# A change to a kernel

A Trainium2 kernel in Tile. Each change is traced through the code before it is run; then its result is given, and at the end why.

## The inputs

From the reference program:

~~~python
kernel_name = 'mk_seq_postln_d1_jaxref_r8_d602ba'
_drawn_inputs = setup_inputs
def setup_inputs(seed: int=0):
    np.random.seed(seed)
    _w = jnp.asarray
    def _L0_attn_setup():
        import jax, jax.numpy as jnp
        import numpy as np
        DIM = 128
        N_HEADS = 16
        B, T = (2, 256)
        key = jax.random.key(seed)
        ks = jax.random.split(key, 9)
        s = 1.0 / np.sqrt(DIM)
        return {'x': jax.random.normal(ks[0], (B, T, DIM), dtype=jnp.float32), 'Wq': jax.random.normal(ks[1], (DIM, DIM), dtype=jnp.float32) * s, 'bq': jnp.zeros((DIM,), dtype=jnp.float32), 'Wk': jax.random.normal(ks[2], (DIM, DIM), dtype=jnp.float32) * s, 'bk': jnp.zeros((DIM,), dtype=jnp.float32), 'Wv': jax.random.normal(ks[3], (DIM, DIM), dtype=jnp.float32) * s, 'bv': jnp.zeros((DIM,), dtype=jnp.float32), 'Wo': jax.random.normal(ks[4], (DIM, DIM), dtype=jnp.float32) * s, 'bo': jnp.zeros((DIM,), dtype=jnp.float32)}
    _L0_attn_in = _L0_attn_setup()
    def _L0_ffn_setup():
        import jax, jax.numpy as jnp
        import numpy as np
        B, S, D, E, F = (2, 128, 128, 14, 256)
        key = jax.random.key(seed)
        k0, k1, k2, k3 = jax.random.split(key, 4)
        h = jax.random.normal(k0, (B, S, D), jnp.float32)
        gate_w = jax.random.normal(k1, (E, D), jnp.float32) * 0.02
        w1 = jax.random.normal(k2, (E, D, F), jnp.float32) * (1.0 / np.sqrt(D).astype(np.float32))
        b1 = jnp.zeros((E, F), jnp.float32)
        w2 = jax.random.normal(k3, (E, F, D), jnp.float32) * (1.0 / np.sqrt(F).astype(np.float32))
        b2 = jnp.zeros((E, D), jnp.float32)
        return {'h': h, 'gate_w': gate_w, 'w1': w1, 'b1': b1, 'w2': w2, 'b2': b2}
    _L0_ffn_in = _L0_ffn_setup()
    _d = {'L0_attn_x': _L0_attn_in['x'], 'L0_attn_Wq': _L0_attn_in['Wq'], 'L0_attn_bq': _L0_attn_in['bq'], 'L0_attn_Wk': _L0_attn_in['Wk'], 'L0_attn_bk': _L0_attn_in['bk'], 'L0_attn_Wv': _L0_attn_in['Wv'], 'L0_attn_bv': _L0_attn_in['bv'], 'L0_attn_Wo': _L0_attn_in['Wo'], 'L0_attn_bo': _L0_attn_in['bo'], 'L0_ffn_gate_w': _L0_ffn_in['gate_w'], 'L0_ffn_w1': _L0_ffn_in['w1'], 'L0_ffn_b1': _L0_ffn_in['b1'], 'L0_ffn_w2': _L0_ffn_in['w2'], 'L0_ffn_b2': _L0_ffn_in['b2']}
    _x0 = _d['L0_attn_x']
    _d['L0_attn_x'] = jax.random.normal(jax.random.fold_in(jax.random.key(seed), 1), (8, 512, 128), dtype=_x0.dtype)
    del _x0
    return _d
def setup_inputs(seed=0):
    import zlib
    import numpy as np
    out = dict(_drawn_inputs(seed))
    spreads = {'L0_attn_bq': (0.0, 0.63),
     'L0_attn_bk': (0.0, 0.8),
     'L0_attn_bv': (0.0, 0.1),
     'L0_attn_bo': (0.0, 0.1),
     'L0_ffn_b1': (0.0, 0.348),
     'L0_ffn_b2': (0.0, 0.1)}
    factors = {}
    for name, (base, spread) in spreads.items():
        noise = np.random.default_rng([zlib.crc32(name.encode()), seed]).standard_normal(out[name].shape)
        drawn = base * np.exp(spread * noise) if base else spread * noise
        out[name] = jnp.asarray(drawn.astype(out[name].dtype))
    for name, factor in factors.items():
        out[name] = (out[name] * factor).astype(out[name].dtype)
    return out
~~~

## The kernel

This version passes the check below. Parts that the changes do not touch are left out, as marked.

~~~python
from contextlib import ExitStack
import concourse.bass as bass
import concourse.tile as tile
from concourse import mybir
from concourse.masks import make_identity
from concourse._compat import with_exitstack
FP = mybir.dt.float32
AF = mybir.ActivationFunctionType
ALU = mybir.AluOpType
AX = mybir.AxisListType
BF = mybir.dt.bfloat16
I32 = mybir.dt.int32
P = 128
HEADS = 16
HD = 8
HS = 32
GH = P // HS
NG = HEADS // GH
PC = 3
KR = PC * PC * HD
KS = KR + PC
RING = 6
LAG = 12
LN_EPS = 1e-5
CLIP = 100.0
NEG = -1.0e30
LOWEST = -3.0e38
BIG = 1.0e6
ROUND = 12582912.0
SB = 2
# ... lines 31 to 49 left out
):
    nc = tc.nc
    B, T, D = x.shape
    E, _, F = w1.shape
    NQ = T // P
    NT = B * NQ
    NFC = F // P
    SCALE = 1.0 / float(D) ** 0.5
    N = B * T
    CAP = N + SB * P
    PW = D + 2
    WW = F + NFC * D + NFC
    BT = SB * P
    EARLY = -(-(2 * (B - 2) * T - E * (BT - 1)) // BT)
    TILES = (2 * N - EARLY * BT + E * (P - 1)) // P
    PAIRS = (TILES - E) // 2
    SINGLES = TILES - 2 * PAIRS
    BLOCKS = [(0, n, SB) for n in range(EARLY)]
# ... lines 68 to 70 left out
    NBLK = len(BLOCKS)
    NU = B * NG
    const = ctx.enter_context(tc.tile_pool(name="const", bufs=1))
    x_v = x.rearrange("b (t p) d -> p (b t) d", p=P)
    out_v = out.rearrange("b (t p) d -> p (b t) d", p=P)
    wnat = const.tile([P, 4, D], FP, tag="wnat", name="wnat")
    for i, w in enumerate((wq, wk, wv, wo)):
        nc.scalar.dma_start(wnat[:, i, :], w)
    x_sb = const.tile([P, NT, D], FP, tag="x_sb", name="x_sb")
    for b in range(B):
        nc.sync.dma_start(x_sb[:, b * NQ : (b + 1) * NQ, :], x_v[:, b * NQ : (b + 1) * NQ, :])
    ident = const.tile([P, P], FP, tag="ident", name="ident")
    make_identity(nc, ident)
    bias_q = const.tile([P, 1], FP, tag="bias_q", name="bias_q")
    bias_k = const.tile([P, 1], FP, tag="bias_k", name="bias_k")
# ... lines 86 to 90 left out
    bv_bc = const.tile([P, D], FP, tag="bv_bc", name="bv_bc")
    bo_bc = const.tile([P, D], FP, tag="bo_bc", name="bo_bc")
    nc.scalar.dma_start(bv_bc, bv.partition_broadcast(P))
    nc.scalar.dma_start(bo_bc, bo.partition_broadcast(P))
    gate_nat = const.tile([E, D], FP, tag="gate_nat", name="gate_nat")
    nc.scalar.dma_start(gate_nat, gate_w)
    b1_nat = const.tile([E * NFC, P], FP, tag="b1_nat", name="b1_nat")
    nc.scalar.dma_start(b1_nat, b1.rearrange("e (c f) -> (e c) f", f=P))
    b2_blk = const.tile([P, NQ, D], FP, tag="b2_blk", name="b2_blk")
# ... lines 100 to 102 left out
    causal_bf = const.tile([P, 2, P], BF, tag="causal_bf", name="causal_bf")
# ... lines 104 to 113 left out
    ident_bf = const.tile([P, P], BF, tag="ident_bf", name="ident_bf")
    make_identity(nc, ident_bf)
    rank = const.tile([P, E], FP, tag="rank", name="rank")
    for e in range(E):
        nc.gpsimd.memset(rank[:, e : e + 1], float(E - e))
    before_bf = const.tile([P, P], BF, tag="before_bf", name="before_bf")
# ... lines 120 to 129 left out
    ones_bf = const.tile([P, P], BF, tag="ones_bf", name="ones_bf")
    nc.gpsimd.memset(ones_bf, 1.0)
    ones = const.tile([P, P], FP, tag="ones", name="ones")
    nc.gpsimd.memset(ones, 1.0)
    power = const.tile([P, NQ], FP, tag="power", name="power")
    nc.gpsimd.memset(power, -0.5)
    def counting(name, shape, pattern, base, mult):
        raw = const.tile([P] + shape, I32, tag=f"{name}_i", name=f"{name}_i")
        nc.gpsimd.iota(raw, pattern=pattern, base=base, channel_multiplier=mult)
        dst = const.tile([P] + shape, FP, tag=name, name=name)
        nc.vector.tensor_copy(dst, raw)
        return dst
    row = counting("row", [1], [[0, 1]], 0, 1)
    base_e = counting("base_e", [E], [[CAP, E]], 0, 0)
    base_w = counting("base_w", [E], [[WW, E]], 0, 0)
    ids = counting("ids", [2, NT], [[N, 2], [P, NT]], 0, 1)
    place = const.tile([P, E], FP, tag="place", name="place")
    nc.vector.tensor_copy(place, base_e)
    wqT = const.tile([P, D], FP, tag="wqT", name="wqT")
    wkT = const.tile([P, D], FP, tag="wkT", name="wkT")
    DE = D + E
    wvX = const.tile([P, DE], FP, tag="wvX", name="wvX")
    woX = const.tile([P, DE], FP, tag="woX", name="woX")
    wvT, woT = wvX[:, 0:D], woX[:, 0:D]
    gate_sum = const.tile([P, E], FP, tag="gate_sum", name="gate_sum")
    gate_bias = const.tile([P, E], FP, tag="gate_bias", name="gate_bias")
    gateT = wvX[:, D:]
    b1T = const.tile([P, E * NFC], FP, tag="b1T", name="b1T")
    v_aug, qr, kr = [], [], []
    for i in range(2):
        va = const.tile([P, NQ, HEADS, HS], FP, tag=f"v_aug{i}", name=f"v_aug{i}")
# ... lines 161 to 163 left out
    minus = const.tile([PC, GH, T], BF, tag="minus", name="minus")
    nc.vector.memset(minus, -1.0)
    ring = const.tile([P, RING, 2, GH, T], BF, tag="ring", name="ring")
    for i in range(RING):
        at = (i - NU % RING) % RING
        qr.append(ring[0:KS, at, 0])
        kr.append(ring[0:KS, at, 1])
        nc.scalar.dma_start(kr[i][KR:KS], minus)
    WR = ring.rearrange("p i s j t -> p (i s j t)").bitcast(FP)
    y_sb = const.tile([P, NT, PW], FP, tag="y_sb", name="y_sb")
    nc.gpsimd.tensor_copy(y_sb[:, :, D + 1], ids[:, 0, :])
    stats = const.tile([P, NT, 2], FP, tag="stats", name="stats")
    w_all = const.tile([P, NT, HS], FP, tag="w_all", name="w_all")
    nc.gpsimd.memset(w_all, 0.0)
    def layernorm_stats(pool, src, t):
        st = pool.tile([P, nc.vector.BN_STATS_DIM], FP, tag="bn", name=f"bn_{t}", bufs=4)
        nc.vector.bn_stats(st, src)
        nc.vector.bn_aggr(stats[:, t, :], st)
    def layernorm_scale(pool, c, n):
        ts = slice(c * NQ, (c + 1) * NQ)
        rstd = pool.tile([P, NQ], FP, tag="rstd", name=f"rstd_{n}_{c}")
        shift = pool.tile([P, NQ], FP, tag="shift", name=f"shift_{n}_{c}")
        nc.gpsimd.tensor_scalar(rstd, stats[:, ts, 1], LN_EPS, 1.0, ALU.add, ALU.mult)
        nc.gpsimd.tensor_tensor(rstd, rstd, power, ALU.pow)
        nc.gpsimd.tensor_tensor(shift, stats[:, ts, 0], rstd, ALU.mult)
        nc.gpsimd.tensor_scalar(shift, shift, -1.0, 0.0, ALU.mult, ALU.add)
        return rstd, shift
    dram = ctx.enter_context(tc.tile_pool(name="dram", bufs=1, space=bass.MemoryType.DRAM))
    XS = dram.tile([E * CAP, PW], FP, tag="XS", name="XS")
    OS = dram.tile([2 * N, D], FP, tag="OS", name="OS")
    scatters = {}
    plan = ctx.enter_context(tc.tile_pool(name="plan", bufs=1))
    into = ctx.enter_context(tc.tile_pool(name="into", bufs=6))
    def scatter(key, dst, idx, src, bound):
        inst = nc.gpsimd.indirect_dma_start(
            dst,
            bass.IndirectOffsetOnAxis(ap=idx, axis=0),
            src,
            None,
            bounds_check=bound,
            oob_is_err=False,
        )
        tc.declare_no_dep(inst.ins, group=key, reason="no two of them write the same row")
        tc.add_to_no_dep_group(key, inst.ins)
        scatters.setdefault(key, []).append(inst.ins)
        return inst
    def after_scatters(inst, those):
        for s in those:
            tc.add_manual_dep(
                inst.ins,
                s.name,
                mybir.DependencyInfo(mybir.DependencyClass.Sync, mybir.DependencyReason.DATA),
                reason="reads what they wrote",
            )
    UN = 5
    BSTEP = NG * UN
    with tc.tile_pool(name="work", bufs=2) as work, tc.tile_pool(
        name="scratch", bufs=2, space=bass.MemoryType.DRAM
    ) as scratch, tc.tile_pool(
        name="ps_m", bufs=2, space=bass.MemoryType.PSUM
    ) as ps_m, ExitStack() as inner, tc.manual_schedule():
        probs = inner.enter_context(tc.tile_pool(name="probs", bufs=6))
        ps_u = inner.enter_context(
            tc.tile_pool(name="ps_u", bufs=3, space=bass.MemoryType.PSUM)
        )
        def bank(name, dt=FP):
            return ps_m.tile([P, 2048 // mybir.dt.size(dt)], dt, tag="bank", name=name)
        def unit(name):
            return ps_u.tile([P, 2, T], FP, tag="unit", name=name)
        wt = bank("wt")
        for i in range(4):
            nc.tensor.transpose(wt[:, i * P : (i + 1) * P], wnat[:, i, :], ident)
        for i, dst in enumerate((wqT, wkT)):
            nc.vector.tensor_copy(
                dst.rearrange("p (g d j) -> p g d j", j=GH, d=HD),
                wt[:, i * P : (i + 1) * P].rearrange("p (g j d) -> p g d j", j=GH, d=HD),
            )
        for i, dst in ((2, wvT), (3, woT)):
            nc.vector.tensor_copy(dst, wt[:, i * P : (i + 1) * P])
        gt = bank("gt")
        nc.tensor.transpose(gt[:, 0:E], gate_nat, ident[:E, :E])
        nc.vector.tensor_copy(gateT, gt[:, 0:E])
        bo_t = bank("bo_t")
        nc.tensor.transpose(bo_t[:, 0:P], bv_bc, ident)
        bvT = work.tile([P, T], FP, tag="num", name="bvT")[:, 0:P]
        nc.vector.tensor_copy(bvT, bo_t[:, 0:P])
        nc.tensor.matmul(bo_t[:, P : 2 * P], bvT, woT, start=True, stop=True)
        nc.vector.tensor_tensor(bo_bc, bo_bc, bo_t[:, P : 2 * P], ALU.add)
        nc.tensor.transpose(bo_t[:, 2 * P : 3 * P], bo_bc, ident)
        boT = work.tile([P, T], FP, tag="num", name="boT")[:, 0:P]
        nc.vector.tensor_copy(boT, bo_t[:, 2 * P : 3 * P])
        gp = bank("gp")
        for i, w in enumerate((wnat[:, 3, :], boT, ones)):
            nc.tensor.matmul(gp[:, i * P : i * P + E], w, gateT, start=True, stop=True)
        for i, dst in enumerate((woX[:, D:], gate_bias, gate_sum)):
            nc.vector.tensor_copy(dst, gp[:, i * P : i * P + E])
        bt = bank("bt")
        nc.tensor.transpose(bt[:, 0 : E * NFC], b1_nat, ident[: E * NFC, : E * NFC])
        nc.vector.tensor_copy(b1T, bt[:, 0 : E * NFC])
        jobs = {}
        def at(step, fn, *args):
            jobs.setdefault(step, []).append((fn, args))
        xTs, attns, pieces = {}, {}, {}
        def load_xT(b):
            tp = bank(f"xt_{b}")
            for t in range(NQ):
                nc.tensor.transpose(tp[:, t * P : (t + 1) * P], x_sb[:, b * NQ + t, :], ident)
            xTs[b] = work.tile([P, T], FP, tag="xT", name=f"xT_{b}")
            nc.scalar.copy(xTs[b], tp)
        xgs, lgs = {}, {}
        def wide_bank(name):
            ps = bank(name)
            return ps[:, 0 : 2 * DE].rearrange("p (t w) -> p t w", w=DE)
        def values(b):
            xgs[b] = work.tile([P, NQ, E], FP, tag="xg", name=f"xg_{b}", bufs=4)
            for half in range(2):
                vp = wide_bank(f"v_{b}_{half}")
                ts = slice(2 * half, 2 * half + 2)
                for t in range(2):
                    nc.tensor.matmul(
                        vp[:, t, :],
                        xTs[b][:, (2 * half + t) * P : (2 * half + t + 1) * P],
                        wvX,
                        start=True,
                        stop=True,
                    )
                nc.scalar.copy(
# ... lines 291 to 297 left out
        def split(step, b, w, bias, nm):
            ps = bank(f"{nm}_{b}")
            nc.tensor.matmul(ps, w, xTs[b], start=True, stop=True)
            pc = work.tile([P, PC, T], BF, tag=f"{nm}pc", name=f"{nm}pc_{b}", bufs=1)
            nc.scalar.activation(pc[:, 0, :], ps, AF.Identity, bias=bias)
            rest = work.tile([P, T], FP, tag=f"{nm}rest", name=f"{nm}rest_{b}", bufs=1)
# ... lines 304 to 306 left out
            sc = scratch.tile([NG * HD, PC, GH, T], BF, tag=f"{nm}sc", name=f"{nm}sc_{b}")
            pieces[nm, b] = sc
            def store(cs):
                for c in cs:
                    nc.sync.dma_start(sc[:, c].rearrange("d j t -> d j t"), pc[:, c, :])
            def others():
                nc.scalar.copy(pc[:, 1, :], rest)
                nc.vector.tensor_tensor(pc[:, 2, :], rest, pc[:, 1, :], ALU.subtract)
            if step < 0:
                others()
                store(range(PC))
            else:
                at(step + 1, others)
                at(step + 1, store, (0,))
                at(step + 2, store, (1, 2))
        def load_rows(u):
            b, g = divmod(u, NG)
            q, k = (
                pieces[nm, b][g * HD : (g + 1) * HD].rearrange("d c j t -> d c (j t)")
# ... lines 326 to 339 left out
        def scores(ps, col, u, j, qb, first):
            W = (qb + 1) * P
            nc.tensor.matmul(
                ps[:, col : col + W],
                qr[u % RING][0:KR, j, qb * P : (qb + 1) * P],
                kr[u % RING][0:KR, j, :W],
                start=first,
                stop=False,
                skip_group_check=True,
            )
        def mask(out, n):
            nc.tensor.matmul(
                out,
                ident_bf,
                causal_bf[:, 0:n, :],
                start=False,
                stop=True,
                skip_group_check=True,
            )
        def front(u, i):
            if i == 0:
                marks[u] = work.tile([P, GH, 8], FP, tag="mx", name=f"mx_{u}")
            mx = marks[u]
            ps = unit(f"f_{u}_{i}")
            for half in range(2):
                bk = ps[:, half, :]
                if i == 0:
                    for s in range(2):
                        scores(bk, s * 2 * P, u, 2 * half + s, 1, s == 0)
                    mask(bk.rearrange("p (s k) -> p s k", s=2)[:, :, P:], 2)
                elif i < 3:
                    j = 2 * (i - 1) + half
                    scores(bk, 0, u, j, 2, True)
                    scores(bk, 3 * P, u, j, 0, False)
                    mask(bk[:, 2 * P :].rearrange("p (s k) -> p s k", s=2), 2)
                else:
                    scores(bk, 0, u, 2 * (i - 3) + half, 3, True)
                    mask(bk[:, 3 * P :].unsqueeze(1), 1)
            if i == 0:
                nc.vector.reduce_max(
                    mx[:, :, 5], ps.rearrange("p b (s k) -> p (b s) k", s=2), axis=AX.X
                )
            elif i < 3:
                j = 2 * (i - 1)
                nc.vector.reduce_max(
                    mx[:, j : j + 2, 1:5],
                    ps.rearrange("p b (s k) -> p b s k", k=P),
                    axis=AX.X,
                )
            else:
                j = 2 * (i - 3)
                nc.vector.reduce_max(mx[:, j : j + 2, 7], ps, axis=AX.X)
            if i == 2:
                nc.vector.reduce_max(mx[:, :, 6], mx[:, :, 1:4], axis=AX.X)
        def shift_pieces(u):
            mx = marks.pop(u)[:, :, 4:8]
            mp = work.tile([P, PC, GH, NQ], BF, tag="mp", name=f"mp_{u}")
            rest = work.tile([P, GH, NQ], FP, tag="mrest", name=f"mrest_{u}")
            nc.gpsimd.tensor_copy(mp[:, 0], mx)
            nc.gpsimd.tensor_tensor(rest, mx, mp[:, 0], ALU.subtract)
            nc.gpsimd.tensor_copy(mp[:, 1], rest)
            nc.gpsimd.tensor_tensor(mp[:, 2], rest, mp[:, 1], ALU.subtract)
            marks[u] = mp
        def shift_rows(u):
            mp = marks.pop(u)
            n = PC * NQ * GH
            tp = bank(f"mt_{u}", BF)
            nc.tensor.transpose(tp[:n, :P], mp.rearrange("p c j q -> p (c j q)"), ident_bf)
            mt = work.tile([n, P], BF, tag="mt", name=f"mt_{u}")
            nc.scalar.copy(mt, tp[:n, :P])
            nc.sync.dma_start(
                qr[u % RING][KR:KS].rearrange("c j (q t) -> c (j q) t", t=P),
                mt,
            )
        avs, pts, outs, sums = {}, {}, {}, {}
        QUICK = B - 2
        PLAN = (12, 13, 14, 15, 16, 16, 20)
        def shifted(ps, col, u, j, kb, first):
            W = T - kb * P
            nc.tensor.matmul(
                ps[:, col : col + W],
                kr[u % RING][:, j, kb * P : (kb + 1) * P],
                qr[u % RING][:, j, kb * P :],
                start=first,
                stop=True,
                skip_group_check=True,
            )
        def select(pt, view, n):
            nc.gpsimd.affine_select(
                out=view,
                in_=view,
                pattern=[[0, k] for k in n] + [[1, P]],
                compare_op=ALU.is_ge,
                fill=0.0,
                base=0,
                channel_multiplier=-1,
            )
        def back(u, i):
            ps = unit(f"b_{u}_{i}")
            for half in range(2):
                bk = ps[:, half, :]
                if i < 2:
                    shifted(bk, 0, u, 2 * i + half, 0, True)
                elif i < 4:
                    j = 2 * (i - 2) + half
                    shifted(bk, 0, u, j, 1, True)
                    shifted(bk, 3 * P, u, j, 3, False)
                else:
                    for s in range(2):
                        shifted(bk, s * 2 * P, u, 2 * half + s, 2, s == 0)
            pt = probs.tile([P, 2, T], FP, tag="pt", name=f"pt_{u}_{i}")
            nc.scalar.activation(pt, ps, AF.Exp, scale=SCALE)
            if i < 2:
                select(pt, pt[:, :, 0:P], (2,))
            elif i < 4:
                for c in (0, 3):
                    select(pt, pt[:, :, c * P : (c + 1) * P], (2,))
            else:
                select(pt, pt.rearrange("p b (s k) -> p (b s) k", s=2)[:, :, 0:P], (4,))
            pts[u, i] = pt
        def product(u, kb):
            b, g = divmod(u, NG)
            if kb == 0:
                avs[u] = bank(f"av_{u}")
            W = T - kb * P
            for j in range(GH):
                if kb == 2:
                    p = pts[u, 4][:, j // 2, j % 2 * 2 * P :][:, :W]
                else:
                    first = 0 if kb == 0 else 2
                    p = pts[u, first + j // 2][:, j % 2, (3 * P if kb == 3 else 0) :][:, :W]
                nc.tensor.matmul(
                    avs[u][HS * j : HS * (j + 1), kb * P :],
                    v_aug[b % 2][:, kb, g * GH + j, :],
# ... lines 474 to 477 left out
        def evacuate(u):
            outs[u] = work.tile([P, T], FP, tag="oT", name=f"oT_{u}", bufs=3)
            nc.scalar.copy(outs[u], avs.pop(u))
            b, g = divmod(u, NG)
            if b < QUICK:
                if g == 0:
                    sums[b] = scratch.tile([NG, P, T], FP, tag="osc", name=f"osc_{b}")
                nc.sync.dma_start(sums[b][g], outs.pop(u))
        RW = HEADS * T // P
        def divisors(b):
            sc = sums[b].rearrange("g (j s) t -> (g j) s t", s=HS)
            den = work.tile([P, RW], FP, tag="den", name=f"den_{b}")
            for i in range(P // RW):
                rows = slice(i * HEADS // 2, (i + 1) * HEADS // 2)
                nc.sync.dma_start(
                    den[i * RW : (i + 1) * RW, :],
                    sc[rows, HD, :].rearrange("h (c t) -> h c t", t=RW),
                )
            num = work.tile([P, T], FP, tag="num", name=f"num_{b}")
            nc.sync.dma_start(num, sc[:, 0:HD, :])
            outs["n", b] = num, den
        def invert(b):
            num, den = outs["n", b]
            nc.vector.reciprocal(den, den)
            rd = scratch.tile([HEADS, T], FP, tag="rd", name=f"rd_{b}")
            nc.sync.dma_start(rd.rearrange("h (c t) -> (h c) t", t=RW), den)
            rec = work.tile([P, T], FP, tag="recT", name=f"recT_{b}", bufs=1)
            nc.sync.dma_start(rec, rd.unsqueeze(1).to_broadcast([HEADS, HD, T]))
            outs["n", b] = num, rec
        def multiply(b):
            num, rec = outs.pop(("n", b))
            eng = nc.gpsimd if b < B - 3 else nc.vector
            eng.tensor_tensor(num, num, rec, ALU.mult)
            outs["a", b] = num, outs.pop(("x", b))
        def divide(u):
            b, g = divmod(u, NG)
            oT = outs.pop(u)
            tr = bank(f"tr_{u}")
            for qb in range(NQ):
                nc.tensor.transpose(
                    tr[:, qb * P : (qb + 1) * P], oT[:, qb * P : (qb + 1) * P], ident
                )
            tr_v = tr.rearrange("p (q j s) -> p q j s", j=GH, s=HS)
            rec = work.tile([P, NQ, GH, 1], FP, tag="rec", name=f"rec_{u}")
            nc.vector.reciprocal(rec, tr_v[:, :, :, HD : HD + 1])
            if g == 0:
                attns[b] = work.tile(
                    [P, NQ, NG, GH, HD], FP, tag="attn", name=f"attn_{b}", bufs=1
                )
            nc.vector.tensor_tensor(
                attns[b][:, :, g],
                tr_v[:, :, :, 0:HD],
                rec.to_broadcast([P, NQ, GH, HD]),
                ALU.mult,
            )
        def project(b):
            attn = attns.pop(b)
            tp = bank(f"at_{b}")
            for qb in range(NQ):
                nc.tensor.transpose(
                    tp[:, qb * P : (qb + 1) * P],
                    attn[:, qb].rearrange("p g j d -> p (g j d)"),
                    ident,
                )
            aT = work.tile([P, T], FP, tag="aT", name=f"aT_{b}", bufs=1)
            nc.scalar.copy(aT, tp)
            outs["a", b] = aT, outs.pop(("x", b))
        def add_bias(b):
            xb = work.tile([P, NQ, D], FP, tag="xb", name=f"xb_{b}")
            nc.gpsimd.tensor_tensor(
                xb,
                x_sb[:, b * NQ : (b + 1) * NQ, :],
                bo_bc.unsqueeze(1).to_broadcast([P, NQ, D]),
                ALU.add,
            )
            outs["x", b] = xb
        def residual(b):
            aT, xb = outs.pop(("a", b))
            lgs[b] = work.tile([P, NQ, E], FP, tag="lg", name=f"lg_{b}")
            xg = xgs.pop(b)
            for half in range(2):
                op = wide_bank(f"op_{b}_{half}")
                ts = slice(2 * half, 2 * half + 2)
                for t in range(2):
                    nc.tensor.matmul(
                        op[:, t, :],
                        aT[:, (2 * half + t) * P : (2 * half + t + 1) * P],
                        woX,
                        start=True,
                        stop=True,
                    )
                nc.vector.tensor_tensor(
                    y_sb[:, b * NQ + 2 * half : b * NQ + 2 * half + 2, 0:D],
                    op[:, :, 0:D],
                    xb[:, ts, :],
                    ALU.add,
                )
                nc.vector.tensor_tensor(lgs[b][:, ts, :], op[:, :, D:], xg[:, ts, :], ALU.add)
        def statistics(b, blocks):
            for qb in blocks:
                layernorm_stats(work, y_sb[:, b * NQ + qb, 0:D], b * NQ + qb)
        def load_weights(e):
            at_e = WR[:, e * WW : (e + 1) * WW]
            nc.sync.dma_start(at_e[:, 0:F], w1[e])
            nc.sync.dma_start(
                at_e[:, F : F + NFC * D].rearrange("p (c d) -> p c d", c=NFC),
                w2[e].rearrange("(c p) d -> p c d", p=P),
            )
            nc.vector.tensor_copy(at_e[:, F + NFC * D :], b1T[:, e * NFC : (e + 1) * NFC])
        def route(b):
            ts = slice(b * NQ, (b + 1) * NQ)
            def rt(name, shape, dt=FP):
                return work.tile([P] + shape, dt, tag=name, name=f"{name}_{b}")
            def over_e(a):
                return a.to_broadcast([P, NQ, E])
# ... lines 593 to 604 left out
            def normalise(blocks):
                for i in blocks:
                    t = b * NQ + i
                    nc.scalar.activation(
                        y_sb[:, t, 0:D],
                        y_sb[:, t, 0:D],
                        AF.Identity,
                        bias=shift[:, i : i + 1],
                        scale=rstd[:, i : i + 1],
                    )
# ... lines 615 to 631 left out
            second = work.tile([P, NQ, PW], FP, tag="second", name=f"second_{b}")
# ... lines 633 to 691 left out
        def fill_place():
            place_i = plan.tile([P, E], I32, tag="place_i", name="place_i")
            nc.vector.tensor_copy(place_i, place)
            return place_i
        def fill(place_i, e):
            eng = (nc.sync, nc.scalar)[e % 2]
            to = eng.value_load(
                place_i[0:1, e : e + 1], min_val=e * CAP, max_val=e * CAP + N
            )
            inst = eng.dma_start(
                XS[bass.ds(to, BT), :].rearrange("(p s) w -> p s w", s=SB),
                y_sb[:, 0:SB, :],
            )
            tc.declare_no_dep(inst.ins, group="XS", reason="no two of them write the same row")
            tc.add_to_no_dep_group("XS", inst.ins)
            scatters.setdefault("XS", []).append(inst.ins)
        def planning(n, base, count, blocks, tiles, limit=None):
            size = float(tiles * P)
            def pl(name, shape=(E,), dt=FP, bufs=1):
                return plan.tile([P, *shape], dt, tag=name, name=f"{name}_{n}", bufs=bufs)
# ... lines 712 to 766 left out
            if count is not None:
                valid = pl("valid", (P,))
                nc.vector.tensor_copy(valid, bp[:, 2 * P : 3 * P])
                yield
                beyond = pl(f"beyond_{tiles}", (tiles, P))
                for s in range(tiles):
                    nc.vector.tensor_scalar(
                        beyond[:, s, :], valid, float(s * P), row, ALU.subtract, ALU.is_le
# ... lines 775 to 778 left out
        bases = [
            plan.tile([P, E], FP, tag=f"base_{n}", name=f"base_{n}") for n in range(2)
        ]
        def in_blocks(name, count, size, shift):
            n = plan.tile([P, E], FP, tag=name, name=name)
            nc.vector.tensor_scalar(
                n, count, 1.0 / size, shift + 0.25 / size, ALU.mult, ALU.add
            )
            nc.vector.tensor_scalar(n, n, ROUND, -ROUND, ALU.add, ALU.add)
            return n
        def tokens(n, base):
            count = plan.tile([P, E], FP, tag=f"count_{n}", name=f"count_{n}")
            nc.vector.tensor_tensor(count, place, base, ALU.subtract)
            return count
        def plan_early():
            full = in_blocks("full", tokens(0, base_e), BT, -0.5)
            yield from planning(0, base_e, None, full, SB, EARLY)
        def plan_late():
            for n, tiles, limit in ((1, SB, PAIRS), (2, 1, None)):
                count = tokens(n, bases[n - 1])
                left = in_blocks(f"left_{n}", count, P, (P - 1.0) / P - 0.5)
                if n == 1:
                    left = in_blocks("pairs", left, SB, -0.5)
                yield from planning(n, bases[n - 1], count, left, tiles, limit)
                yield
        def step_of(u, i):
            return u * UN + i
        def proceed(step, steps, pace):
            for _ in range(pace):
                if next(steps, steps) is steps:
                    return
            at(step + 1, proceed, step + 1, steps, pace)
        for e in range(E):
            place_of = ((e + 1) * WW - 1) // (GH * T)
            at(step_of(NU - RING + place_of, UN) + LAG + 3, load_weights, e)
        for b in range(B):
            s0 = (b - 1) * BSTEP
# ... lines 816 to 820 left out
            for g in range(NG):
                u = b * NG + g
                at(max(step_of(u - RING, UN) + LAG, s0 + (10, 13, 15, 18)[g], -1), load_rows, u)
        for u in range(NU):
            b, g = divmod(u, NG)
            f, k = step_of(u, 0), step_of(u, 0) + LAG
            at(f + 4, shift_pieces, u)
            at(f + 7, shift_rows, u)
# ... lines 829 to 832 left out
            at(k + 6, evacuate, u)
            if b >= QUICK and u < NU - 1:
                at(k + 7, divide, u)
            if g < NG - 1:
                continue
            if b < QUICK:
# ... lines 839 to 841 left out
                at(k + 15, multiply, b)
                r = k + (17 if b == QUICK - 1 else 22)
            elif b < B - 1:
                at(k + 3, add_bias, b)
                at(k + 8, project, b)
                r = k + 9
            else:
                at(k, add_bias, b)
                break
            at(r, residual, b)
            if b == QUICK - 1:
                at(r, statistics, b, range(NQ))
                at(r + 2, proceed, r + 2, route(b), 1)
            elif b < QUICK:
                at(r + 1, statistics, b, (0, 1))
                at(r + 2, statistics, b, (2, 3))
                at(r + 3, proceed, r + 3, route(b), 1)
            else:
                at(r + 1, statistics, b, range(NQ))
                at(r + 2, proceed, r + 2, route(b), 2)
            if b == B - 3:
                early = plan_early()
                for n in PLAN:
                    at(r + n, next, early, None)
                r_early = r + PLAN[-1] + 1
        blocks = {}
        def load(i):
            of, n, tiles = BLOCKS[i]
            at_row = nc.sync.value_load(
                wheres[of][0:1, 0, n : n + 1], min_val=0, max_val=E * CAP - tiles * P
            )
            xb = into.tile([P, SB, PW], FP, tag="xb", name=f"bxb_{i}")[:, 0:tiles, :]
            inst = nc.sync.dma_start(
                xb, XS[bass.ds(at_row, tiles * P), :].rearrange("(s p) w -> p s w", p=P)
            )
            if i == 0:
                early_rows = scatters["XS"][: 2 * NQ * (B - 2)]
                assert len(early_rows) == 2 * NQ * (B - 2)
                after_scatters(inst, early_rows)
            if i < EARLY:
                tc.declare_no_dep(
                    inst.ins,
                    group="XS",
                    keep=early_rows if i == 0 else (),
                    reason="rows of the first sequences, and behind the first load",
                )
                tc.add_to_no_dep_group("XS", inst.ins)
            elif i == EARLY:
                after_scatters(inst, scatters["XS"])
            blocks[i] = [xb]
        AHEAD = 4
        for i in range(AHEAD):
            at(r_early, load, i)
        s = -2
        while s < NU * UN + LAG + 1 or s + 1 in jobs:
            s += 1
            if 0 <= s - LAG < NU * UN:
                back(*divmod(s - LAG, UN))
            if 0 <= s < NU * UN:
                front(*divmod(s, UN))
            for fn, args in jobs.pop(s, ()):
                fn(*args)
        inner.close()
        ffn = inner.enter_context(tc.tile_pool(name="ffn", bufs=3, reuse_waits="tile"))
        ps_x, ps_h, ps_o = (
            inner.enter_context(
                tc.tile_pool(
                    name=n, bufs=2, space=bass.MemoryType.PSUM, reuse_waits="tile"
                )
            )
            for n in ("ps_x", "ps_h", "ps_o")
        )
        def weights(i):
            of, n, _ = BLOCKS[i]
            at_w = nc.scalar.value_load(
                wheres[of][0:1, 1, n : n + 1], min_val=0, max_val=(E - 1) * WW
            )
            wt = ffn.tile([P, WW], FP, tag="wt", name=f"wt_{i}", bufs=4)
            nc.scalar.copy(wt, WR[:, bass.ds(at_w, WW)])
            blocks[i].insert(1, wt)
        def turn(i):
            of, n, tiles = BLOCKS[i]
            xb = blocks[i][0]
            tp = ps_x.tile([P, BT], FP, tag="x", name=f"x_{i}")[:, 0 : tiles * P]
            for s in range(tiles):
                nc.tensor.transpose(tp[:, s * P : (s + 1) * P], xb[:, s, 0:D], ident)
            xT = ffn.tile([P, BT], FP, tag="xT", name=f"bxT_{i}")[:, 0 : tiles * P]
            nc.vector.tensor_copy(xT, tp)
            to = xb[:, :, D + 1]
            if of:
                to = ffn.tile([P, SB], FP, tag="to", name=f"bto_{i}")[:, 0:tiles]
                nc.vector.tensor_tensor(to, xb[:, :, D + 1], beyonds[of][:, :, n], ALU.max)
            to_i = ffn.tile([P, SB], I32, tag="to_i", name=f"bto_i_{i}", bufs=NBLK)[:, 0:tiles]
            nc.vector.tensor_copy(to_i, to)
            blocks[i] += [xT, to_i]
        def expert_in(i):
            xb, wt, xT, to_i = blocks[i]
            hp = ps_h.tile([P, NFC, BT], FP, tag="h", name=f"h_{i}")[:, :, 0 : xT.shape[1]]
            hT = ffn.tile([P, NFC, BT], FP, tag="hT", name=f"hT_{i}")[:, :, 0 : xT.shape[1]]
            for f in range(NFC):
                nc.tensor.matmul(
                    hp[:, f, :], wt[:, f * P : (f + 1) * P], xT, start=True, stop=True
                )
            for f in range(NFC):
                c = F + NFC * D + f
                nc.scalar.activation(
                    hT[:, f, :], hp[:, f, :], AF.Gelu, bias=wt[:, c : c + 1]
                )
            blocks[i].append(hT)
        def expert_out(i):
            xb, wt, xT, to_i, hT = blocks.pop(i)
            op = ps_o.tile([P, SB, D], FP, tag="o", name=f"o_{i}")
            ob = ffn.tile([P, SB, D], FP, tag="ob", name=f"ob_{i}", bufs=8)
            tiles = BLOCKS[i][2]
            for s in range(tiles):
                for f in range(NFC):
                    nc.tensor.matmul(
                        op[:, s, :],
                        hT[:, f, s * P : (s + 1) * P],
                        wt[:, F + f * D : F + (f + 1) * D],
                        start=(f == 0),
                        stop=(f == NFC - 1),
                    )
            for s in range(tiles):
                nc.vector.tensor_scalar(
                    ob[:, s, :], op[:, s, :], xb[:, s, D : D + 1], 0.0, ALU.mult, ALU.add
                )
                scatter("OS", OS[:, :], to_i[:, s : s + 1], ob[:, s, :], 2 * N - 1)
        acc = z_sb = x_sb
        def biases(c):
            ts = slice(c * NQ, (c + 1) * NQ)
            wp = bank(f"wp_{c}")
            nc.tensor.transpose(
                wp[:, 0:P],
                w_all[:, ts, :].rearrange("p t s -> p (t s)"),
                ident,
            )
            wT = ffn.tile([P, P], FP, tag="wT", name=f"wT_{c}")
            nc.vector.tensor_copy(wT, wp[:, 0:P])
            bp = bank(f"bp_{c}")
            nc.tensor.matmul(
                bp, wT, b2_blk.rearrange("p t d -> p (t d)"), start=True, stop=True
            )
            nc.vector.tensor_tensor(
                acc[:, ts, :],
                bp.rearrange("p (t d) -> p t d", d=D),
                y_sb[:, ts, 0:D],
                ALU.add,
            )
        def begin(i):
            weights(i)
            turn(i)
        u, b = NU - 1, B - 1
        last_route = route(b)
        def go_on(n):
            for _ in range(n):
                next(last_route, None)
        def fills(es):
            for e in es:
                fill(place_i, e)
        begin(0)
        divide(u)
        begin(1)
        project(b)
        expert_in(0)
        residual(b)
        statistics(b, range(NQ))
        for i in range(NBLK):
            if i + AHEAD < NBLK:
                load(i + AHEAD)
            if i < 3:
                go_on(1)
            if i == 3:
                place_i = fill_place()
                late = plan_late()
                fills(range(0, 4))
                go_on(4)
            if i == 4:
                fills(range(4, 8))
                go_on(4)
            if i + 2 < NBLK:
                begin(i + 2)
            if i < 3:
                go_on(1)
            for _ in range(2 if i == 3 else i in (4, 5, 7, 8, 9, 10)):
                next(late)
            if i + 1 < NBLK:
                expert_in(i + 1)
            if i < 3:
                go_on(1)
            if i == 5:
                fills(range(8, E))
            if 3 <= i < 11:
                next(late, None)
            expert_out(i)
            if i >= 12 and i % 4 == 0 and (i - 12) // 4 < B:
                biases((i - 12) // 4)
        for steps in (last_route, late):
            assert next(steps, steps) is steps
        out_k = OS.rearrange("(k t p) d -> k p t d", k=2, p=P)
        got, sums, scales = {}, {}, {}
        def gather(c):
            got[c] = []
            for k, eng in enumerate((nc.sync, nc.scalar)):
                o = ffn.tile([P, NQ, D], FP, tag=f"o{k}", name=f"o{k}_{c}", bufs=6)
                inst = eng.dma_start(o, out_k[k][:, c * NQ : (c + 1) * NQ, :])
                if c == 0:
                    after_scatters(inst, scatters["OS"])
                got[c].append(o)
        def add_up(c):
            sums[c] = bank(f"sum_{c}").rearrange("p (t d) -> p t d", d=D)
            parts = acc[:, c * NQ : (c + 1) * NQ, :], *got.pop(c)
            for i, part in enumerate(parts):
                nc.tensor.matmul(sums[c], ident, part, start=(i == 0), stop=(i == 2))
        def residual_2(c):
            ts = slice(c * NQ, (c + 1) * NQ)
            z = z_sb[:, ts, :]
            nc.vector.tensor_scalar(z, sums.pop(c), CLIP, -CLIP, ALU.min, ALU.max)
            nc.vector.tensor_tensor(z, z, y_sb[:, ts, 0:D], ALU.add)
            for i in range(NQ):
                layernorm_stats(ffn, z_sb[:, c * NQ + i, :], c * NQ + i)
            scales[c] = layernorm_scale(ffn, c, 1)
        def store(c):
            rstd, shift = scales.pop(c)
            for i in range(NQ):
                t = c * NQ + i
# ... lines 1068 to 1075 left out
            nc.sync.dma_start(out_v[:, ts, :], z_sb[:, ts, :])
        inner.close()
        ffn = inner.enter_context(tc.tile_pool(name="tail", bufs=3, reuse_waits="tile"))
        for c in range(6):
# ... lines 1080 to 1088 left out
_INS = [
# ... lines 1090 to 1104 left out
_OUTS = [((8, 512, 128), "float32")]
def kernel(**inputs):
# ... lines 1107 to 1110 left out
    from concourse.bass_utils import run_bass_kernel_spmd as _run
    nc = _bacc.Bacc("TRN2", target_bir_lowering=False, num_devices=1)
    arrays, args = {}, []
    for name in _INS:
        a = _np.ascontiguousarray(inputs[name])
        arrays[f"in_{name}_dram"] = a
        args.append(nc.dram_tensor(f"in_{name}_dram", a.shape, _mybir.dt.from_np(a.dtype), kind="ExternalInput").ap())
    for i, (shape, dtype) in enumerate(_OUTS):
        dt = _mybir.dt.from_np(_np.dtype(dtype))
        args.append(nc.dram_tensor(f"out_{i}_dram", shape, dt, kind="ExternalOutput").ap())
    with _tile.TileContext(nc) as tc:
        kernel_body(tc, *args)
    r = _run(nc, [arrays], core_ids=[0])
    got = tuple(r.results[0][f"out_{i}_dram"] for i in range(len(_OUTS)))
    return got[0]
~~~

## The check

Each version is built for the chip and then run in the instruction-level simulator with its race detector on. The run must end, and the outputs must be finite and agree with the reference within bounds. A version can fail by a data race, a semaphore race, a deadlock, NaN or inf, wrong values, a read of memory that it has not written, or a refusal by the build. The simulator fills memory that was never written with NaN and refuses most reads of bytes that still belong to an earlier tile. Tile gives a tile its slot at its first write; tiles of one tag take their slots in the order in which the code first writes them, while other ready work may be reordered; a deadlock over slots is found when the kernel is built.

## Change 1, to the kernel above

~~~diff
--- before.py
+++ after.py
@@ -222,8 +222,11 @@
     ) as scratch, tc.tile_pool(
         name="ps_m", bufs=2, space=bass.MemoryType.PSUM
     ) as ps_m, ExitStack() as inner, tc.manual_schedule():
-        probs = inner.enter_context(tc.tile_pool(name="probs", bufs=6))
-        ps_u = inner.enter_context(
+        FIRST = 2
+        first = inner.enter_context(tc.tile_pool(name="first", bufs=1))
+        held = inner.enter_context(ExitStack())
+        probs = held.enter_context(tc.tile_pool(name="probs", bufs=6))
+        ps_u = held.enter_context(
             tc.tile_pool(name="ps_u", bufs=3, space=bass.MemoryType.PSUM)
         )
         def bank(name, dt=FP):
@@ -413,7 +416,8 @@
             )
         avs, pts, outs, sums = {}, {}, {}, {}
         QUICK = B - 2
-        PLAN = (12, 13, 14, 15, 16, 16, 20)
+        TURNED = 2
+        PLAN = (16, 17, 18, 18, 19, 20, 21)
         def shifted(ps, col, u, j, kb, first):
             W = T - kb * P
             nc.tensor.matmul(
@@ -435,21 +439,39 @@
                 channel_multiplier=-1,
             )
         def back(u, i):
+            on_pe = u >= NU - TURNED
+            def hide(out):
+                if on_pe:
+                    nc.tensor.matmul(
+                        out,
+                        causal_bf[:, 0, :],
+                        ident_bf,
+                        start=False,
+                        stop=True,
+                        skip_group_check=True,
+                    )
             ps = unit(f"b_{u}_{i}")
             for half in range(2):
                 bk = ps[:, half, :]
                 if i < 2:
                     shifted(bk, 0, u, 2 * i + half, 0, True)
+                    hide(bk[:, 0:P])
                 elif i < 4:
                     j = 2 * (i - 2) + half
                     shifted(bk, 0, u, j, 1, True)
                     shifted(bk, 3 * P, u, j, 3, False)
+                    hide(bk[:, 0:P])
+                    hide(bk[:, 3 * P :])
                 else:
                     for s in range(2):
                         shifted(bk, s * 2 * P, u, 2 * half + s, 2, s == 0)
+                    for s in range(2):
+                        hide(bk[:, s * 2 * P : (s * 2 + 1) * P])
             pt = probs.tile([P, 2, T], FP, tag="pt", name=f"pt_{u}_{i}")
             nc.scalar.activation(pt, ps, AF.Exp, scale=SCALE)
-            if i < 2:
+            if on_pe:
+                pass
+            elif i < 2:
                 select(pt, pt[:, :, 0:P], (2,))
             elif i < 4:
                 for c in (0, 3):
@@ -858,7 +880,7 @@
                 at(r + 3, proceed, r + 3, route(b), 1)
             else:
                 at(r + 1, statistics, b, range(NQ))
-                at(r + 2, proceed, r + 2, route(b), 2)
+                at(r + 4, proceed, r + 4, route(b), 2)
             if b == B - 3:
                 early = plan_early()
                 for n in PLAN:
@@ -889,49 +911,32 @@
             elif i == EARLY:
                 after_scatters(inst, scatters["XS"])
             blocks[i] = [xb]
-        AHEAD = 4
-        for i in range(AHEAD):
-            at(r_early, load, i)
-        s = -2
-        while s < NU * UN + LAG + 1 or s + 1 in jobs:
-            s += 1
-            if 0 <= s - LAG < NU * UN:
-                back(*divmod(s - LAG, UN))
-            if 0 <= s < NU * UN:
-                front(*divmod(s, UN))
-            for fn, args in jobs.pop(s, ()):
-                fn(*args)
-        inner.close()
-        ffn = inner.enter_context(tc.tile_pool(name="ffn", bufs=3, reuse_waits="tile"))
-        ps_x, ps_h, ps_o = (
-            inner.enter_context(
-                tc.tile_pool(
-                    name=n, bufs=2, space=bass.MemoryType.PSUM, reuse_waits="tile"
-                )
-            )
-            for n in ("ps_x", "ps_h", "ps_o")
-        )
         def weights(i):
             of, n, _ = BLOCKS[i]
             at_w = nc.scalar.value_load(
                 wheres[of][0:1, 1, n : n + 1], min_val=0, max_val=(E - 1) * WW
             )
-            wt = ffn.tile([P, WW], FP, tag="wt", name=f"wt_{i}", bufs=4)
+            pool = first if i % (2 * FIRST) < FIRST else ffn
+            wt = pool.tile([P, WW], FP, tag="wt", name=f"wt_{i}", bufs=FIRST)
             nc.scalar.copy(wt, WR[:, bass.ds(at_w, WW)])
             blocks[i].insert(1, wt)
         def turn(i):
             of, n, tiles = BLOCKS[i]
             xb = blocks[i][0]
-            tp = ps_x.tile([P, BT], FP, tag="x", name=f"x_{i}")[:, 0 : tiles * P]
+            if i < FIRST:
+                tp = bank(f"x_{i}")[:, 0 : tiles * P]
+            else:
+                tp = ps_x.tile([P, BT], FP, tag="x", name=f"x_{i}")[:, 0 : tiles * P]
             for s in range(tiles):
                 nc.tensor.transpose(tp[:, s * P : (s + 1) * P], xb[:, s, 0:D], ident)
-            xT = ffn.tile([P, BT], FP, tag="xT", name=f"bxT_{i}")[:, 0 : tiles * P]
+            pool, n = (first, FIRST) if i < FIRST else (ffn, 3)
+            xT = pool.tile([P, BT], FP, tag="xT", name=f"bxT_{i}", bufs=n)[:, 0 : tiles * P]
             nc.vector.tensor_copy(xT, tp)
             to = xb[:, :, D + 1]
             if of:
                 to = ffn.tile([P, SB], FP, tag="to", name=f"bto_{i}")[:, 0:tiles]
                 nc.vector.tensor_tensor(to, xb[:, :, D + 1], beyonds[of][:, :, n], ALU.max)
-            to_i = ffn.tile([P, SB], I32, tag="to_i", name=f"bto_i_{i}", bufs=NBLK)[:, 0:tiles]
+            to_i = (first if i < FIRST else ffn).tile([P, SB], I32, tag="to_i", name=f"bto_i_{i}", bufs=NBLK if i>=FIRST else FIRST)[:, 0:tiles]
             nc.vector.tensor_copy(to_i, to)
             blocks[i] += [xT, to_i]
         def expert_in(i):
@@ -967,6 +972,34 @@
                     ob[:, s, :], op[:, s, :], xb[:, s, D : D + 1], 0.0, ALU.mult, ALU.add
                 )
                 scatter("OS", OS[:, :], to_i[:, s : s + 1], ob[:, s, :], 2 * N - 1)
+        def begin(i):
+            weights(i)
+            turn(i)
+        AHEAD = 4
+        START = 3
+        for i in range(AHEAD):
+            at(r_early, load, i)
+        for i in range(FIRST):
+            at(r_early + START + i, begin, i)
+        s = -2
+        while s < NU * UN + LAG + 1 or s + 1 in jobs:
+            s += 1
+            if 0 <= s - LAG < NU * UN:
+                back(*divmod(s - LAG, UN))
+            if 0 <= s < NU * UN:
+                front(*divmod(s, UN))
+            for fn, args in jobs.pop(s, ()):
+                fn(*args)
+        held.close()
+        ffn = held.enter_context(tc.tile_pool(name="ffn", bufs=3, reuse_waits="tile"))
+        ps_x, ps_h, ps_o = (
+            held.enter_context(
+                tc.tile_pool(
+                    name=n, bufs=2, space=bass.MemoryType.PSUM, reuse_waits="tile"
+                )
+            )
+            for n in ("ps_x", "ps_h", "ps_o")
+        )
         acc = z_sb = x_sb
         def biases(c):
             ts = slice(c * NQ, (c + 1) * NQ)
@@ -988,9 +1021,6 @@
                 y_sb[:, ts, 0:D],
                 ALU.add,
             )
-        def begin(i):
-            weights(i)
-            turn(i)
         u, b = NU - 1, B - 1
         last_route = route(b)
         def go_on(n):
@@ -999,11 +1029,9 @@
         def fills(es):
             for e in es:
                 fill(place_i, e)
-        begin(0)
+        expert_in(0)
         divide(u)
-        begin(1)
         project(b)
-        expert_in(0)
         residual(b)
         statistics(b, range(NQ))
         for i in range(NBLK):
~~~

### Trace

1. The diff, hunk by hunk.
   - Pools: a new `first` pool (bufs=1). `probs` and `ps_u` move to a nested stack `held`.
   - `TURNED = 2`, and `PLAN` moves from 12..20 to 16..21, still seven entries.
   - `back`: for the last two units, `hide` adds a PE mask to the `unit` banks and the Pool `select` is skipped.
   - `route(6)` starts at `r + 4` instead of `r + 2`.
   - `weights`: `wt` alternates between `first` and `ffn`, two slots each.
   - `turn`: `x_i` uses `bank` for i < 2; `xT` and `to_i` come from `first` or `ffn`; a line assigns `pool, n`.
   - `begin(0)` and `begin(1)` become jobs at `r_early + 3` and `+ 4`; the driver loop moves below the helper definitions.
   - The tail drops the old begins and calls `expert_in(0)` first.

2. `hide` operands. Is the mask the right way round? `mask` uses `ident_bf` stationary and causal moving, giving causal[q,k] in a [q,k] bank. `back` has kr stationary, so its bank is [k,q]. `hide` computes `causal_bf[:, 0, :]`.T @ `ident_bf`, which is causal[q,k] at [k,q]. Both operands are bf16 in SBUF and the output is 128 fp32 columns of PSUM. The orientation is right.

3. `hide` accumulation.
   - For i = 2, `shifted(bk, 0, u, j, 1, True)` clears the bank's bits and writes columns 0..383. kb=3 then writes 384..511 with the bits clear, so it overwrites. `hide` at 0..127 and 384..511 finds bits set and adds.
   - For i = 4, s=0 covers 0..255 and s=1 covers 256..511. Both precede the hides at 0..127 and 256..383.
   - The Trainium skill's PSUM page says a matmul without `first_mm` adds where the bit is set, and TensorE writes land in issue order.
   - The masked columns equal those `select` covered. Exp of a large negative is 0, so `pt` is finite. This holds.

4. Schedule numbers. NU = 32, UN = 5, LAG = 12.
   - For b = 5, u = 23: k = 115 + 12 = 127, r = 144. The plan runs at 160, 161, 162, 162, 163, 164, 165; `r_early` = 144 + 21 + 1 = 166. Loads go at 166, begins at 169 and 170.
   - For b = 6, u = 27: k = 147, r = 156, so `route(6)` starts at 160, the same step as the first `next(early)`. Does `place` already hold sequence 6 when `tokens(0, base_e)` reads it? `at` appends, and b = 5 registers its calls first, so the early plan reads `place` before route(6) runs. The printed read of `place` is in the first `next`. Planning's later segments are left out.

5. Weights before `begin(0)`. WW = 256 + 256 + 2 = 514. 14 · 514 = 7196 floats, and a ring slot is 2048 floats, so `place_of` runs 0..3. `load_weights` goes at (26 + p)·5 + 5 + 12 + 3 = 150, 155, 160, 165. All are emitted before step 169. Units 30 and 31 have u % 6 = 0 and 1, and `at` = 4 and 5, floats 8192 upward. The weight copy cannot touch their rows.

6. Slots.
   - `wt`: i % 4 < 2 goes to `first`. `wt_4` reuses `wt_0`'s slot; `begin(4)` runs at loop i = 2, after `expert_out(0)`. `wt_6` reuses `wt_2`'s at i = 4, after `expert_out(2)` at i = 2.
   - `xT` and `to_i` in `first` have two tiles for two slots. `x_0` and `x_1` are each filled and copied inside one call, so no bank is held across jobs.
   - `begin(0)` and `begin(1)` have `of` = 0, so they never reach the `ffn` pool before it exists: 0 and 1 satisfy i < FIRST and i % 4 < 2.

7. Stacks. `held` is entered in `inner` after `first`. `held.close()` frees `probs` and `ps_u`, then takes `ffn` and three PSUM pools; `inner.close()` later unwinds all. Order is last-in, first-out. The `first` argument in `scores` and the local in `product` do not rebind the pool for `weights`.

8. Names in `turn`. It opens with `of, n, tiles = BLOCKS[i]`. The new line is `pool, n = (first, FIRST) if i < FIRST else (ffn, 3)`. Is `n` read again? Yes: `beyonds[of][:, :, n]`, under `if of:`. For every i ≥ 2 the name then holds 3, the buffer count, and not the block's number. `weights` and `load` still use the true `n`, so weights and rows belong to one block and the validity mask to another.

9. How many blocks this touches. N = 4096, BT = 256.
   - EARLY = ceil((6144 − 14·255)/256) = ceil(2574/256) = 11. TILES = (8192 − 2816 + 1778)//128 = 55. PAIRS = 20, SINGLES = 15, NBLK = 46.
   - Blocks 0..10 have `of` = 0 and escape. The 35 late blocks have it set, per `plan_late`'s planning indices 1 and 2 (the construction of BLOCKS is partly left out). All pairs use column 3, all singles use column 3.

10. What column 3 does. `beyond[:, s, :]` is built from `valid` minus s·P compared `is_le` with `row`: true for rows past the block's count. The next lines are left out, but `ALU.max` with the destination row and `scatter`'s `bounds_check` of 2N − 1 with `oob_is_err=False` show its use: such rows get a destination out of range and are skipped.
    - First single with a count larger than single 3's: its valid rows above that count are skipped. Those OS rows get no write.
    - A block with a smaller count: rows past its end are filler from `fill`, which copies `y_sb[:, 0:SB, :]` with destinations 0..255. They now overwrite real rows, breaking "no two of them write the same row".
    - Single counts can differ, so real singles may exceed column 3 unless it happens to be the largest. If fewer than four singles are real, column 3 masks everything.

11. Where it appears. OS is a DRAM tile, and no printed line initialises it. `gather` reads all of it after the scatters; rows skipped in step 10 hold the NaN fill. The check then likely stops on NaN.

12. Weighing. The mask, schedule, slots and stacks hold on the printed lines. The rebound `n` affects every late block on every schedule. Forecast: valid rows are dropped, unwritten OS rows carry NaN into the sum, and the check stops on NaN. Plain wrong values from filler overwrites, or a report on the doubled rows as a race, are the lesser alternatives.

Verdict before the run: it produces NaN or inf (chance of passing: 3 in 100).

### Result

The version failed with a data race.

~~~text
RaceCondition: Single-core race (core 0)
WRITE(OS_183) without proper synchronization with prior op WRITE(OS_183) that updates DMASW2_49 to 176, but this WRITE only waited on DMASW2_49 >= 160. Both are SDMA packets (numbered per (queue, engine) ring, over the whole run, in the order their producers registered them): prior is packet #82 on SWDGE queue 0 (qPoolDynamic) engine 3; current is packet #87 on SWDGE queue 0 (qPoolDynamic) engine 13: different SDMA engines of one queue, and nothing but a waited semaphore orders packets across engines. Remedy: wait the earlier DMA's semaphore before issuing the later one, or keep every packet o [cut]
Prior Instruction I-6089 :  PL DMACopy wait:S[DVE_49]>=672 out=[dt.float32@OS_183_set:[[128, 8192], [1, 128]]] in=[dt.float32@ob_9_6081_set:[[256, 128], [1, 128]], dt.int32@bto_i_9_5935_set:[[2, 128], [1, 1]], R[Pool_val_8191_6087]] queue=qPoolDynamic mode=Copy oob_is_err=False cce_op=AluOpType.bypass single_packet=False ant_dge_precooked=False  update:S[DMASW2_49]+=16
Current Instruction I-6204 :  PL DMACopy wait:S[DVE_49]>=687 out=[dt.float32@OS_183_set:[[128, 8192], [1, 128]]] in=[dt.float32@ob_11_6192_set+128:[[256, 128], [1, 128]], dt.int32@bto_i_11_6068_set+1:[[2, 128], [1, 1]], R[Pool_val_8191_6202]] queue=qPoolDynamic mode=Copy oob_is_err=False cce_op=AluOpType.bypass single_packet=False ant_dge_precooked=False  update:S[DMASW7_49]+=16
~~~

## Trying a fix

Step 8 found it, and step 10 named the doubled writes. The prior write is block 9's `ob_9`, whose `of` is 0; the current one is `ob_11` with `bto_i_11` at +1, the first late block, masked by column 3 because `n` is rebound. Its filler rows likely strike rows block 9 wrote.

~~~diff
--- before.py
+++ after.py
@@ -930,6 +930,6 @@
             for s in range(tiles):
                 nc.tensor.transpose(tp[:, s * P : (s + 1) * P], xb[:, s, 0:D], ident)
-            pool, n = (first, FIRST) if i < FIRST else (ffn, 3)
-            xT = pool.tile([P, BT], FP, tag="xT", name=f"bxT_{i}", bufs=n)[:, 0 : tiles * P]
+            pool, slots = (first, FIRST) if i < FIRST else (ffn, 3)
+            xT = pool.tile([P, BT], FP, tag="xT", name=f"bxT_{i}", bufs=slots)[:, 0 : tiles * P]
             nc.vector.tensor_copy(xT, tp)
             to = xb[:, :, D + 1]
~~~

With the slot count under its own name, `beyonds[of][:, :, n]` again takes the block's own column, so filler rows go out of bounds and no row is written twice. No tile, slot count or order changes. What remains is a second fault that this one hid, in the moved begins, the later plan or the PE mask; the trace found those sound on the printed lines, so a pass is likely. Chance of passing: 85 in 100.

The patched version passed the check.

The run confirms that the rebound `n` was the fault; the patched version was not run on a chip. The patch cures it: each late block reads its own mask column again, while pools, begins and the PE mask stay as the change set them, so nothing is given up. That filler met rows of block 9 stays likely, since no destinations are printed. The lines that finish `beyonds` and the late entries of `BLOCKS` are left out, so how a column marks the filler rows is inferred from their use. `hide` and the later plan passed along, but no run tested either alone.

## Why change 1 failed

The deciding rule: a no-dependency declaration between scatters is sound only if the destinations left in range after the mask are unique, or if something else orders the writes that share one, since Tile then adds no wait for the overlap. Before the change `turn` did not assign `n` again after unpacking it, so the block's number survived to the mask. On a chip the Trainium skill's DMA page applies: nothing orders DMAs across engines, so filler that lands last replaces a token's result.

The trace in hindsight. Step 8 found the cause and step 10 named the outcome: filler rows "overwrite real rows, breaking "no two of them write the same row"". Step 12 went wrong by ranking "a report on the doubled rows as a race" below NaN.

The printed order speaks for the race: `gather` is written after every `expert_out`, so a doubled write comes up before a missing row is read, and `declare_no_dep` had removed the waits that overlapping writes of `OS` would otherwise bring.

Step 10 also reasoned mainly from singles. Pairs come first, from block 11, and may have filler too: `left_1` rounds tiles up before `pairs` rounds down, so the second tile of a pair can be partial. Step 11's NaN remains plausible, but the failing version was not run past the race. Step 12's "affects every late block" is too wide: a late block whose own number is 3 still reads its own column. The trace named no other fault, and the patched version showed none.

To carry over. When an edit assigns to a local name, check whether the function has already bound it, and look for later reads that mean the earlier value. If that value feeds the destinations of scatters declared independent, expect an overlap that nothing else orders to be reported as a race at the scatter, before a later read of missing rows.
